# A change to a kernel

A Trainium2 kernel in raw Bass. Each change is traced through the code before it is run; then its result is given, and at the end why.

## The inputs

From the reference program:

~~~python
kernel_name = 'mk_prb_d2_jaxref_r8_3f9177'
~~~

The reference program's inputs, by name, type and shape:

~~~text
L0_attn_x: float32 [1, 2048, 128]
L0_attn_W_attn: float32 [3072, 128]
L0_attn_b_attn: float32 [3072]
L0_attn_W_proj: float32 [128, 1024]
L0_attn_b_proj: float32 [128]
L0_ffn_weight: float32 [128, 128]
L1_attn_ln1_g: float32 [128]
L1_attn_ln1_b: float32 [128]
L1_attn_Wd: float32 [128, 128]
L1_attn_bd: float32 [128]
L1_attn_Wbc: float32 [32, 128]
L1_attn_bbc: float32 [32]
L1_attn_A_log: float32 [128, 16]
L1_attn_D: float32 [128]
L1_attn_ln2_g: float32 [128]
L1_attn_ln2_b: float32 [128]
L1_attn_W1: float32 [512, 128]
L1_attn_b1: float32 [512]
L1_attn_W2: float32 [128, 512]
L1_attn_b2: float32 [128]
L1_ffn_gate_W: float32 [8, 128]
L1_ffn_w1_e: float32 [8, 128, 512]
L1_ffn_w3_e: float32 [8, 128, 512]
L1_ffn_w2_e: float32 [8, 512, 128]
L1_ffn_w1_s: float32 [8, 128, 64]
L1_ffn_w3_s: float32 [8, 128, 64]
L1_ffn_w2_s: float32 [8, 64, 128]
~~~

## The kernel

This version passes the check below. Parts that the changes do not touch are left out, as marked.

~~~python
from contextlib import ExitStack
import numpy as np
# ... lines 3 to 9 stand in the diff
ACT = mybir.ActivationFunctionType
AX_X = mybir.AxisListType.X
ds = bass.ds
P = 128
T = 2048
C = 128
H = 16
HD = 64
NP = H // 2
NT = T // P
CH = 512
NC4 = T // CH
# ... lines 22 to 29 stand in the diff
def chunks(t):
    n = P * (t + 1)
    return [(c, min(c + CH, n)) for c in range(0, n, CH)]
def units(t):
    n = P * (t + 1)
    return [(c, min(c + 2 * CH, n)) for c in range(0, n, 2 * CH)]
def first_unit(t):
    return sum(H * len(units(u)) for u in range(t))
def first_chunk(t):
    return sum(H * len(chunks(u)) for u in range(t))
def first_mask_chunk(t):
# ... lines 41 to 50 stand in the diff
        def sb(name, shape, dt=F32):
            return ctx.enter_context(nc.sbuf_tensor(name, shape, dt))
        def sem(name):
            return ctx.enter_context(nc.semaphore(name))
        wide = ctx.enter_context(nc.psum_tensor("wide", [P, 8 * CH], F32))
        banks = [wide[:, i * CH:(i + 1) * CH] for i in range(8)]
        q_dram = nc.dram_tensor("q_dram", [NP, P, T], F32).ap()
        q0_dram = nc.dram_tensor("q0_dram", [HD, T + 1], F32).ap()
        bc_dram = nc.dram_tensor("bc_dram", [2 * NS, T], F32).ap()
        row_dram = nc.dram_tensor("row_dram", [NT, T], F32).ap()
        keysT = sb("keysT", [P, NP, T])
        values = sb("values", [P, NT, H * HD])
        resT = sb("resT", [P, T])
        wpT = sb("wpT", [P, NP, C])
# ... lines 65 to 72 stand in the diff
            return region[:, at:at + n]
        waT = part(0, 3 * H * HD)
        xn = part(3072, T).rearrange("p (t c) -> p t c", t=NT)
        xnT = part(5120, T)
        q_stage = [part(7168 + CH * i, CH) for i in range(2)]
        bv_all = part(8192, H * HD)
        wsT = part(9216, C)
        wneg = part(9344, C)
# ... lines 81 to 87 stand in the diff
        zf = part(6 * T + 2 * P, P)
        y = part(6 * T + 3 * P, H * HD)
        yT = part(6 * T + 3 * P + H * HD, H * HD)
        stats = small[:, 0:96].rearrange("p (t s) -> p t s", t=NT)
        mv = small[:, 96:128].rearrange("p (t s) -> p t s", t=NT)
        rstd = small[:, 128:144]
        bqk = small[:, 144:160]
        bqn = small[:, 160:168]
        bp = small[:, 168:169]
        mins = small[:, 170:178]
        bias = small[:, 178:180]
        sums = small[:, 180:182]
        rsum = small[:, 182:184]
# ... lines 101 to 108 stand in the diff
        s_cst, s_x, s_wa, s_b, s_wp = L("s_cst"), L("s_x"), L("s_wa"), L("s_b"), L("s_wp")
        s_zero, s_mv, s_sd, s_rs, s_xn, s_xt = L("s_zero"), L("s_mv"), L("s_sd"), L("s_rs"), L("s_xn"), L("s_xt")
        s_xnT, s_bq, s_ws, s_proj, s_pa, s_pv_ev = L("s_xnT"), L("s_bq"), L("s_ws"), L("s_proj"), L("s_pa"), L("s_pv_ev")
        s_qd = [L("s_qd0"), L("s_qd1")]
# ... lines 113 to 118 stand in the diff
                 + [("k", p, c) for p in range(1, NP) for c in range(NC4)]
                 + [("v", t, c) for t in range(NT) for c in range(2)]
                 + [("s", 0, c) for c in range(NC4)])
        by_act = [n for n, x in enumerate(prods) if x[0] in "qk"]
        by_dve = [n for n, x in enumerate(prods) if x[0] in "vs"]
        def evacuated(eng, n):
            if n in by_act:
                eng.wait_ge(s_pa, by_act.index(n) + 1)
            else:
                eng.wait_ge(s_pv_ev, by_dve.index(n) + 1)
        s_zq = [L("s_zq0"), L("s_zq1")]
        s_zpad = L("s_zpad")
        s_qk = L("s_qk")
        s_ttr = L("s_ttr")
        s_mb = L("s_mb")
        s_exp = L("s_exp")
        s_tr = L("s_tr")
        s_cp = L("s_cp")
# ... lines 137 to 141 left out
        s_relu = L("s_relu")
        s_msk = L("s_msk")
        s_fmm = L("s_fmm")
        s_fcp = L("s_fcp")
        s_big = L("s_big")
        s_row = L("s_row")
# ... lines 148 to 153 stand in the diff
        s_pr = L("s_pr")
        s_res = L("s_res")
        kv = keysT[:, :, :].rearrange("p a n -> p (a n)")
        vv = values[:, :, :].rearrange("p a n -> p (a n)")
        def tiles(x):
            return x.rearrange("p (t c) -> p t c", t=NT)
# ... lines 160 to 233 left out
        def _(sp):
# ... lines 235 to 249 left out
            for i in range(NP * NC4):
# ... lines 251 to 254 left out
                if p == 0:
                    sp.dma_start(q0_dram[:, 1 + c * CH:1 + (c + 1) * CH], q_stage[i % 2][0:HD, :]).then_inc(s_q0[i % 2], 16)
            def load_zf(t):
                if t > 0:
                    sp.wait_ge(s_fqk, first_mask_chunk(t))
                sp.dma_start(zf[0:HD, :], q0_dram[:, t * P:(t + 1) * P]).then_inc(s_zf, 16)
            def load_zq(t, h, par):
                if not (t == 0 and isinstance(h, int) and h < 2):
                    prev = first_unit(t) + len(units(t)) * (h - 1)
                    if isinstance(h, int) and h < 2:
                        prev = first_unit(t) - len(units(t - 1)) * (1 - h)
                    sp.wait_ge(s_qk, prev)
                pair = h // 2 if isinstance(h, int) else (h - par) // 2
                dst = zq[par][HD * par:HD * par + HD, :]
                src = q_dram[ds(pair, 1), HD * par:HD * par + HD, t * P:(t + 1) * P]
                sp.dma_start(dst, src.rearrange("a p n -> (a p) n")).then_inc(s_zq[par], 16)
            sp.wait_ge(s_q0z, 16)
            for i in range(2):
                sp.wait_ge(s_q0[i], 16 * (NC4 // 2))
# ... lines 274 to 285 stand in the diff
                    sp.wait_ge(s_row, 16 * (t + 1))
                    if searched(t):
                        sp.wait_ge(s_fin, t)
                    if t > 0:
                        sp.wait_ge(s_fmm, first_mask_chunk(t + 1))
                    sp.dma_start(carry[0:1, 0:n], row_dram[t:t + 1, 0:n]).then_inc(s_carry, 16)
# ... lines 292 to 297 stand in the diff
                             (wbc, A["WbcT"]), (wg, A["gate_WT"]), (b2all, A["b2"].to_broadcast([P, C])),
                             (ln1g, A["ln1_g"]), (ln1b, A["ln1_b"]), (bd, A["bd"]), (dskip, A["D"]),
# ... lines 300 to 302 left out
            def weights(e, par):
                if not (isinstance(e, int) and e < 2):
                    sp.wait_ge(s_eo, NC4 * (e - 1))
                for dst, name in ((w1b[par], "w1"), (w3b[par], "w3")):
                    sp.dma_start(dst, A[name][ds(e, 1), :, :].rearrange("a p f -> (a p) f")).then_inc(s_w[par], 16)
                sp.dma_start(w2b[par], A["w2"][ds(e, 1), :, :].rearrange("a (f p) c -> (a p) f c", p=P)).then_inc(s_w[par], 16)
            def rows(n, j):
                if not (isinstance(n, int) and n < 2):
                    sp.wait_ge(s_bx, n - 1)
                sp.dma_start(rowB[j], bc_dram[ds(n, 1), :].to_broadcast([P, T])).then_inc(s_bb[j], 16)
# ... lines 313 to 339 left out
        def _(pool):
# ... lines 341 to 344 left out
            for t in range(NT):
                pen = penalty[t % 2]
# ... lines 347 to 351 left out
                nc.gpsimd.affine_select(out=pen[:, lo:lo + w], in_=pen[:, lo:lo + w], compare_op=ALU.is_ge, fill=0.0,
                                        base=P * t - 2 - lo, pattern=[[-1, w]], channel_multiplier=1).then_inc(s_msk, 1)
                pool.wait_ge(s_fcp, first_mask_chunk(t + 1))
                dg = pen[:, P * t:P * (t + 1)]
                nc.gpsimd.affine_select(out=dg, in_=dg, compare_op=ALU.is_ge, fill=BIG,
                                        base=0, pattern=[[-1, P]], channel_multiplier=1).then_inc(s_big, 1)
                if searched(t):
                    pool.wait_ge(s_fin, t)
                    nc.gpsimd.affine_select(out=dg, in_=dg, compare_op=ALU.not_equal, fill=0.0,
                                            base=0, pattern=[[-1, P]], channel_multiplier=1).then_inc(s_dg, 1)
# ... lines 362 to 373 left out
        def _(act):
# ... lines 375 to 381 left out
            for n in by_act:
                kind, p, c = prods[n]
                act.wait_ge(s_proj, n + 1)
                if kind == "q":
# ... lines 386 to 389 left out
                    nc.scalar.activation(q_stage[nq % 2], banks[n % 8][:, :], ACT.Identity,
                                         bias=bqn[:, p:p + 1], scale=-0.125).then_inc(s_pa, 1)
                    nq += 1
                else:
                    nc.scalar.activation(keysT[:, p, c * CH:(c + 1) * CH], banks[n % 8][:, :], ACT.Identity,
                                         bias=bqk[:, NP + p:NP + p + 1]).then_inc(s_pa, 1)
            def exps(t, h, par):
                n = P * (t + 1)
                act.wait_ge(s_mb, H * t + h + 1)
                if t > 0 or not isinstance(h, int) or h >= 2:
                    act.wait_ge(s_rec, H * t + h - 1)
                x = logit[par][:, 0:n]
                nc.scalar.activation(x, x, ACT.Exp, bias=bias[:, par:par + 1], scale=-1.0,
                                     accum_out=sums[:, par:par + 1]).then_inc(s_exp, 1)
            def copies(t, h):
                k = len(chunks(t))
                for c, (a, b) in enumerate(chunks(t)):
                    i = first_chunk(t) + k * h + c
                    act.wait_ge(s_tr, i + 1)
                    if t > 0 and c == 0:
                        act.wait_ge(s_pvc, first_chunk(t))
                    if not (t == 0 and isinstance(h, int) and h == 0):
                        act.wait_ge(s_pvc, i - k + 1)
                    nc.scalar.activation(probsT[:, a:b], banks[4 + c % 2][:, 0:b - a], ACT.Copy).then_inc(s_cp, 1)
            def outs(t, h, par):
                act.wait_ge(s_pvc, first_chunk(t) + len(chunks(t)) * (h + 1))
                act.wait_ge(s_rec, H * t + h + 1)
                if t > 0:
# ... lines 418 to 438 stand in the diff
                        act.wait_ge(s_pr, t)
                    nc.scalar.activation(yT[:, b * CH:(b + 1) * CH], banks[4 + b][:, :], ACT.Copy).then_inc(s_yc, 1)
            def from_banks(done, dst, first_bank, **affine):
                for b in range(NC4):
                    act.wait_ge(s_tp, done + b + 1)
                    nc.scalar.activation(dst[:, b * CH:(b + 1) * CH], banks[first_bank + b][:, :],
                                         ACT.Identity if affine else ACT.Copy, **affine).then_inc(s_te, 1)
# ... lines 446 to 457 left out
            for c in range(NC4):
                cols = slice(c * CH, (c + 1) * CH)
                act.wait_ge(s_dl, c + 1)
                nc.scalar.activation(delta[:, cols], banks[c][:, :], ACT.Identity, bias=bd).then_inc(s_z, 1)
            for c in range(NC4):
                cols = slice(c * CH, (c + 1) * CH)
                act.wait_ge(s_dl, NC4 + c + 1)
                nc.scalar.activation(bcT[0:2 * NS, cols], banks[4 + c][0:2 * NS, :], ACT.Identity,
                                     bias=bbc[0:2 * NS, :]).then_inc(s_z, 1)
# ... lines 467 to 497 left out
            for i in range(4 * NC4):
                f, c = divmod(i, NC4)
                act.wait_ge(s_ml, i + 1)
                nc.scalar.activation(hidT[:, f, c * CH:(c + 1) * CH], banks[i % 4][:, :], ACT.Gelu,
                                     bias=b1[:, f:f + 1]).then_inc(s_ga, 1)
        @block.tensor
        def _(pe):
            pe.wait_ge(s_cst, 16 * 5)
            for b in range(4):
                for i in range(4):
                    t = 4 * b + i
                    pe.wait_ge(s_xn, t + 1)
                    last = nc.tensor.transpose(banks[b][:, i * P:(i + 1) * P], xn[:, t, :], ident[:, :])
# ... lines 511 to 514 left out
            for n, (kind, p, c) in enumerate(prods):
                if n >= 8:
                    evacuated(pe, n - 8)
                cols = slice(c * CH, (c + 1) * CH)
# ... lines 519 to 522 left out
                elif kind == "v":
                    w, x = xnT[:, p * P:(p + 1) * P], waT[:, 2 * H * HD + c * CH:2 * H * HD + (c + 1) * CH]
                else:
                    w, x = wsT, xnT[:, cols]
                nc.tensor.matmul(banks[n % 8][:, :], w, x, start=True, stop=True).then_inc(s_proj, 1)
            pe.wait_ge(s_stageA, 2)
# ... lines 529 to 557 stand in the diff
                k = len(units(t))
                pair = h // 2 if isinstance(h, int) else (h - par) // 2
# ... lines 560 to 570 stand in the diff
                                            start=True, stop=True)
                    if c % 2 or c == len(chunks(t)) - 1:
                        last.then_inc(s_qk, 1)
            def weigh(t, h, par):
                k = len(chunks(t))
                base = first_chunk(t) + k * h
# ... lines 577 to 586 stand in the diff
                                                   logit[par][:, a + i * P:a + (i + 1) * P], ident[:, :])
                    last.then_inc(s_tr, 1)
                def sum_values(c):
                    a, b = chunks(t)[c]
                    pe.wait_ge(s_cp, base + c + 1)
                    if c == 0 and not (t == 0 and isinstance(h, int) and h < 2):
                        pe.wait_ge(s_y, H * t + h - 1)
                    for i in range((b - a) // P):
                        j = a // P + i
                        last = nc.tensor.matmul(banks[6 + par][:, 0:HD], probsT[:, j * P:(j + 1) * P],
                                                values[:, j, ds(h * HD, HD)], start=(j == 0), stop=(j == t))
                    last.then_inc(s_pvc, 1)
                turn(0)
                for c in range(1, k):
# ... lines 601 to 623 stand in the diff
                    for i in range(4):
# ... lines 625 to 636 stand in the diff
                        last = nc.tensor.transpose(banks[first_bank + b][:, i * P:(i + 1) * P], src(4 * b + i), ident[:, :])
                    last.then_inc(s_tp, 1)
            pe.wait_ge(s_res, NT)
            turn_tiles(lambda t: resT[:, t * P:(t + 1) * P], 0)
# ... lines 641 to 647 left out
            for t in range(NT):
                last = nc.tensor.matmul(banks[4][:, t * NE:(t + 1) * NE], x1T[:, t * P:(t + 1) * P], wg, start=True, stop=True)
            last.then_inc(s_lg, 1)
# ... lines 651 to 658 left out
            def hidden(e, par, c):
                x = x1T[:, c * CH:(c + 1) * CH]
                for f in range(4):
# ... lines 662 to 664 left out
                    cols = slice(f * P, (f + 1) * P)
                    nc.tensor.matmul(banks[2 * (m % 2)][:, :], w1b[par][:, cols], x, start=True, stop=True)
                    nc.tensor.matmul(banks[2 * (m % 2) + 1][:, :], w3b[par][:, cols], x, start=True, stop=True).then_inc(s_h, 1)
            def outputs(e, par, c):
# ... lines 669 to 671 left out
                for i in range(4):
                    for f in range(4):
                        last = nc.tensor.matmul(banks[4 + c % 2][:, i * P:(i + 1) * P], guT[c % 2][:, f, i * P:(i + 1) * P],
# ... lines 675 to 703 left out
            for c in range(NC4):
                for i in range(4):
                    t = 4 * c + i
                    for f in range(4):
                        last = nc.tensor.matmul(banks[4 + c][:, i * P:(i + 1) * P], hidT[:, f, t * P:(t + 1) * P],
# ... lines 709 to 711 left out
        def _(dve):
# ... lines 713 to 729 left out
            nc.vector.tensor_scalar(wneg, wsT, 0.0, None, ALU.is_lt).then_inc(s_bq, 1)
            dve.wait_ge(s_bq, 2)
            nc.vector.scalar_tensor_tensor(out=wsT, in0=wsT, scalar=0.0, in1=wneg, op0=ALU.is_gt, op1=ALU.subtract).then_inc(s_ws, 1)
            for i, n in enumerate(by_dve):
                kind, t, c = prods[n]
                dve.wait_ge(s_proj, n + 1)
                cols = slice(c * CH, (c + 1) * CH)
                if kind == "v":
                    nc.vector.tensor_tensor(values[:, t, cols], banks[n % 8][:, :], bv_all[:, cols], ALU.add).then_inc(s_pv_ev, 1)
                else:
                    nc.vector.scalar_tensor_tensor(out=resT[:, cols], in0=resT[:, cols], scalar=bp, in1=banks[n % 8][:, :],
                                                   op0=ALU.add, op1=ALU.add).then_inc(s_pv_ev, 1)
            dve.wait_ge(s_pv_ev, len(by_dve))
            nc.vector.memset(mins[:, 0:4], 0.0).then_inc(s_stageA, 1)
            dve.wait_ge(s_pa, len(by_act))
# ... lines 745 to 760 stand in the diff
                    nc.vector.tensor_scalar(penalty[t % 2][:, a:b], banks[c][:, 0:b - a], -1.0, 0.0,
                                            ALU.mult, ALU.max).then_inc(s_relu, 1)
# ... lines 763 to 779 stand in the diff
                                                   1.0, 3e38, ALU.add, ALU.min,
                                                   mins[:, 4 * par + c:4 * par + c + 1]).then_inc(s_ttr, 1)
                dve.wait_ge(s_ttr, base + k)
                nc.vector.tensor_reduce(bias[:, par:par + 1], mins[:, 4 * par:4 * par + k], AX_X, ALU.min).then_inc(s_mb, 1)
            def recip(t, h, par):
                dve.wait_ge(s_exp, H * t + h + 1)
# ... lines 786 to 869 stand in the diff
                    nc.vector.bn_stats(st2[:, t, :], src(t)).then_inc(s_stat, 1)
                for t in range(NT):
                    dve.wait_ge(s_stat, at + t + 1)
                    nc.vector.bn_aggr(mv2[:, t, :], st2[:, t, :]).then_inc(s_stat, 1)
                dve.wait_ge(s_stat, at + 2 * NT)
                nc.vector.tensor_scalar(sd2.rearrange("p (t o) -> p t o", o=1), mv2[:, :, 1:2], EPS, None, ALU.add).then_inc(s_stat, 1)
                dve.wait_ge(s_sq, n + 1)
                nc.vector.reciprocal(rs2, sd2).then_inc(s_stat, 1)
                dve.wait_ge(s_stat, at + STAT)
                for t in range(NT):
                    nc.vector.tensor_scalar(dst(t), src(t), mv2[:, t, 0:1], rs2[:, t:t + 1],
                                            ALU.subtract, ALU.mult).then_inc(s_ln, 1)
# ... lines 882 to 937 left out
            def add_up(e, c):
# ... lines 939 to 941 left out
                for i in range(4):
                    t = 4 * c + i
                    last = nc.vector.scalar_tensor_tensor(
# ... lines 945 to 970 left out
            nc.vector.tensor_tensor(acc, acc, x1n, ALU.add).then_inc(s_ac0, 1)
            dve.wait_ge(s_ac0, 2)
            for c in range(NC4):
                dve.wait_ge(s_m2, c + 1)
# ... lines 975 to 985 stand in the diff
    c = np.ascontiguousarray
    g = lambda n: np.asarray(x[n])
    X = g("L0_attn_x")[0]
    a = {"x": X, "xT": X.T, "W_attnT": g("L0_attn_W_attn").T, "b_qkT": g("L0_attn_b_attn")[:2 * H * HD].reshape(-1, P).T,
         "b_v": g("L0_attn_b_attn")[None, 2 * H * HD:], "W_projT": g("L0_attn_W_proj").T, "b_proj": g("L0_attn_b_proj")[:, None],
# ... lines 991 to 1013 left out
~~~

## The check

Each version is built for the chip and then run in the instruction-level simulator with its race detector on. The run must end, and the outputs must be finite and agree with the reference within bounds. A version can fail by a data race, a semaphore race, a deadlock, NaN or inf, wrong values, a read of memory that it has not written, or a refusal by the build. The simulator fills memory that was never written with NaN and refuses most reads of bytes that still belong to an earlier tile.

## Change 1, to the kernel above

~~~diff
--- before.py
+++ after.py
@@ -3,7 +3,7 @@
 import concourse.bass as bass
 from concourse import mybir
 F32 = mybir.dt.float32
-BF16 = mybir.dt.bfloat16
+U16 = mybir.dt.uint16
 F16 = mybir.dt.float16
 I32 = mybir.dt.int32
 ALU = mybir.AluOpType
@@ -22,8 +22,10 @@
 BUDGET = int(T * 0.2) - 1
 BIG = 1e30
 EPS = 1e-5
-BITS = 32
-STEPS = BITS // H
+HI_BITS = 15
+LO_BITS = 16
+BITS = HI_BITS + LO_BITS
+STEPS = 3
 NS = 16
 NE = 8
 F = 512
@@ -41,10 +43,10 @@
     return sum(len(chunks(u)) for u in range(t))
 def searched(t):
     return P * (t + 1) > BUDGET
-def all_pairs(eng, t, body):
+def pairs(eng, t, body, end):
     if t == 0:
         body(0)
-    with eng.Fori(1 if t == 0 else 0, NP - 1) as p:
+    with eng.Fori(1 if t == 0 else 0, end) as p:
         body(p)
 def build(nc, A, out):
     with ExitStack() as ctx:
@@ -65,8 +67,8 @@
         ident = sb("ident", [P, P])
         until = sb("until", [P, P])
         ones = sb("ones", [P, P])
-        bits = sb("bits", [P, BITS], I32)
-        keep3 = sb("keep3", [P, 2])
+        bits = sb("bits", [P, BITS])
+        keep3 = sb("keep3", [P, 2 + NT])
         small = sb("small", [P, 256])
         region = sb("region", [P, 14848])
         def part(at, n):
@@ -81,7 +83,9 @@
         logit = [part(T * i, T) for i in range(2)]
         probsT = part(2 * T, T)
         penalty = [part(3 * T + T * i, T) for i in range(2)]
-        equal = part(5 * T, T // 2).bitcast(BF16)
+        half = part(5 * T, T // 2).bitcast(U16)
+        flags = part(5 * T + T // 2, T // 2).bitcast(U16)
+        side = part(5 * T, T // 2).bitcast(F16)
         rank = part(5 * T + T // 2, T // 2).bitcast(F16)
         carry = part(5 * T, T)
         zq = [part(6 * T + P * i, P) for i in range(2)]
@@ -101,8 +105,10 @@
         low = small[:, 184:185]
         cand = small[:, 185:186]
         count = small[:, 186:187]
-        taken = small[:, 187:188]
+        turn_up = small[:, 187:188]
         need = small[:, 188:189]
+        upper = small[:, 189:190]
+        balance = small[:, 190:191]
         sd = small[:, 192:208]
         zero = small[:, 208:209]
         L = sem
@@ -113,6 +119,7 @@
         s_q0 = [L("s_q00"), L("s_q01")]
         s_q0z = L("s_q0z")
         s_stageA = L("s_stageA")
+        first_searched = min(t for t in range(NT) if searched(t))
         block = ctx.enter_context(nc.Block())
         prods = ([("q", 0, c) for c in range(NC4)] + [("k", 0, c) for c in range(NC4)]
                  + [("q", p, c) for p in range(1, NP) for c in range(NC4)]
@@ -148,6 +155,8 @@
         s_carry = L("s_carry")
         s_srch = L("s_srch")
         s_fin = L("s_fin")
+        s_low = L("s_low")
+        s_side = L("s_side")
         s_dg = L("s_dg")
         s_yt = L("s_yt")
         s_yc = L("s_yc")
@@ -274,12 +283,11 @@
                 sp.wait_ge(s_qd[i], 16 * (NP * NC4 // 2))
             sp.wait_ge(s_stageA, 2)
             load_zf(0)
+            load_zq(0, 0, 0)
+            load_zq(0, 1, 1)
             for t in range(NT):
                 if t + 1 < NT:
                     load_zf(t + 1)
-                load_zq(t, 0, 0)
-                load_zq(t, 1, 1)
-                if t + 1 < NT:
                     sp.wait_ge(s_big, t + 1)
                     n = P * (t + 1)
                     sp.dma_start(row_dram[t:t + 1, 0:n], penalty[t % 2][P - 1:P, 0:n]).then_inc(s_row, 16)
@@ -292,6 +300,9 @@
                 with sp.Fori(1, NP) as p:
                     load_zq(t, 2 * p, 0)
                     load_zq(t, 2 * p + 1, 1)
+                if t + 1 < NT:
+                    load_zq(t + 1, 0, 0)
+                    load_zq(t + 1, 1, 1)
             sp.wait_ge(s_res, NT)
             sp.wait_ge(s_pvc, first_chunk(NT))
             for dst, src in ((w1m, A["W1T"]), (w2m, A["W2T"].rearrange("(f p) c -> p f c", p=P)), (wd, A["WdT"]),
@@ -418,21 +429,36 @@
                     act.wait_ge(s_yt, 2 * t)
                 nc.scalar.activation(y[:, ds(h * HD, HD)], banks[6 + par][:, 0:HD], ACT.Copy,
                                      scale=rsum[:, par:par + 1]).then_inc(s_y, 1)
+            def sides(t):
+                n = P * (t + 1)
+                act.wait_ge(s_low, t - first_searched + 1)
+                nc.scalar.activation(side[:, 0:n], penalty[t % 2][:, 0:n], ACT.Sign, bias=low, scale=-1.0,
+                                     accum_out=balance).then_inc(s_side, 1)
+            exps(0, 0, 0)
             for t in range(NT):
-                exps(t, 0, 0)
-                def two_heads(p, t=t):
-                    copies(t, 2 * p)
-                    exps(t, 2 * p + 1, 1)
-                    outs(t, 2 * p, 0)
-                    copies(t, 2 * p + 1)
-                    exps(t, 2 * p + 2, 0)
-                    outs(t, 2 * p + 1, 1)
-                all_pairs(act, t, two_heads)
-                copies(t, H - 2)
-                exps(t, H - 1, 1)
-                outs(t, H - 2, 0)
+                def head(h, par, t=t):
+                    if t < 4:
+                        exps(t, h + 1, 1 - par)
+                        copies(t, h)
+                    else:
+                        copies(t, h)
+                        exps(t, h + 1, 1 - par)
+                    outs(t, h, par)
+                def two_heads(p):
+                    head(2 * p, 0)
+                    head(2 * p + 1, 1)
+                pairs(act, t, two_heads, NP - 2)
+                head(H - 4, 0)
+                copies(t, H - 3)
+                if t + 1 < NT and searched(t + 1):
+                    sides(t + 1)
+                exps(t, H - 2, 0)
+                outs(t, H - 3, 1)
+                head(H - 2, 0)
                 copies(t, H - 1)
                 outs(t, H - 1, 1)
+                if t + 1 < NT:
+                    exps(t + 1, 0, 0)
                 for b in range(2):
                     act.wait_ge(s_yt, 2 * t + b + 1)
                     if t > 0:
@@ -529,29 +555,25 @@
             pe.wait_ge(s_zpad, 2)
             def mask_scores(t):
                 pe.wait_ge(s_zf, 16 * (t + 1))
-                if t > 1:
-                    pe.wait_ge(s_ttr, first_unit(t - 1))
-                    pe.wait_ge(s_res, t - 1)
-                elif t == 1:
-                    pe.wait_ge(s_relu, 1)
+                k = len(units(t - 1)) if t > 0 else 0
                 for c, (a, b) in enumerate(chunks(t)):
+                    if t > 0 and c % 2 == 0:
+                        pe.wait_ge(s_ttr, first_unit(t - 1) + k + min(c // 2 + 1, k))
                     nc.tensor.matmul(banks[c][:, 0:b - a], zf[0:HD, :], keysT[0:HD, 0, a:b],
                                      start=True, stop=True).then_inc(s_fqk, 1)
             def mask_sums(t):
                 pe.wait_ge(s_msk, 2 * t + 2)
+                k = len(units(t - 1)) if t > 0 else 0
                 if t > 0:
                     pe.wait_ge(s_carry, 16 * t)
-                    pe.wait_ge(s_cp, first_chunk(t - 1))
-                    if t > 1:
-                        pe.wait_ge(s_yc, 2 * (t - 1))
-                base = first_mask_chunk(t)
                 for c, (a, b) in enumerate(chunks(t)):
-                    pe.wait_ge(s_fcp, base + c - 1) if base + c > 1 else None
+                    if t > 0 and c % 2 == 0:
+                        pe.wait_ge(s_ttr, first_unit(t - 1) + 2 * k + min(c // 2 + 1, k))
                     carried = min(b, P * t)
-                    last = nc.tensor.matmul(banks[4 + c % 2][:, 0:b - a], until[:, :], penalty[t % 2][:, a:b],
+                    last = nc.tensor.matmul(banks[c][:, 0:b - a], until[:, :], penalty[t % 2][:, a:b],
                                             start=True, stop=carried <= a)
                     if carried > a:
-                        last = nc.tensor.matmul(banks[4 + c % 2][:, 0:carried - a], ones[0:1, :], carry[0:1, a:carried],
+                        last = nc.tensor.matmul(banks[c][:, 0:carried - a], ones[0:1, :], carry[0:1, a:carried],
                                                 start=False, stop=True)
                     last.then_inc(s_fmm, 1)
             def scores(t, h, par):
@@ -560,11 +582,15 @@
                 pe.wait_ge(s_zq[par], 16 * (NP * t + pair + 1))
                 for c, (a, b) in enumerate(chunks(t)):
                     if isinstance(h, int) and h == 0:
-                        if c == 0:
-                            if t > 0:
-                                pe.wait_ge(s_ttr, first_unit(t))
-                                pe.wait_ge(s_res, t)
-                            pe.wait_ge(s_relu, first_mask_chunk(min(t + 2, NT)))
+                        if t == 0:
+                            pe.wait_ge(s_fcp, 1)
+                        elif c % 2 == 0:
+                            before = len(units(t - 1))
+                            pe.wait_ge(s_ttr, first_unit(t) - before + min(c // 2 + 1, before))
+                    elif isinstance(h, int) and h == 2 and t + 1 < NT:
+                        pe.wait_ge(s_relu, first_mask_chunk(t + 1) + c + 1)
+                    elif isinstance(h, int) and h == 3 and t + 1 < NT:
+                        pe.wait_ge(s_fcp, first_mask_chunk(t + 1) + c + 1)
                     elif c % 2 == 0:
                         pe.wait_ge(s_ttr, first_unit(t) + k * (h - 1) + c // 2 + 1)
                     last = nc.tensor.matmul(banks[c][:, 0:b - a], zq[par], keysT[:, ds(pair, 1), a:b].rearrange("p a n -> p (a n)"),
@@ -577,10 +603,8 @@
                 pe.wait_ge(s_exp, H * t + h + 1)
                 def turn(c):
                     a, b = chunks(t)[c]
-                    if c == 0:
-                        pe.wait_ge(s_fcp, first_mask_chunk(min(t + 2, NT)))
-                        if t > 0:
-                            pe.wait_ge(s_yc, 2 * t)
+                    if c == 0 and t > 0:
+                        pe.wait_ge(s_yc, 2 * t)
                     pe.wait_ge(s_cp, base + c if c == 0 and k % 2 else base + c - 1) if k > 1 or t > 0 or not isinstance(h, int) or h > 0 else None
                     for i in range((b - a) // P):
                         last = nc.tensor.transpose(banks[4 + c % 2][:, i * P:(i + 1) * P],
@@ -601,23 +625,7 @@
                     turn(c)
                     sum_values(c - 1)
                 sum_values(k - 1)
-            mask_scores(0)
-            mask_sums(0)
-            for t in range(NT):
-                if t + 1 < NT:
-                    mask_scores(t + 1)
-                scores(t, 0, 0)
-                if t + 1 < NT:
-                    mask_sums(t + 1)
-                def two_heads(p, t=t):
-                    scores(t, 2 * p + 1, 1)
-                    weigh(t, 2 * p, 0)
-                    scores(t, 2 * p + 2, 0)
-                    weigh(t, 2 * p + 1, 1)
-                all_pairs(pe, t, two_heads)
-                scores(t, H - 1, 1)
-                weigh(t, H - 2, 0)
-                weigh(t, H - 1, 1)
+            def turn_outputs(t):
                 pe.wait_ge(s_y, H * (t + 1))
                 pe.wait_ge(s_cp, first_chunk(t + 1))
                 for b in range(2):
@@ -625,12 +633,42 @@
                         k = 4 * b + i
                         last = nc.tensor.transpose(banks[4 + b][:, i * P:(i + 1) * P], y[:, k * P:(k + 1) * P], ident[:, :])
                     last.then_inc(s_yt, 1)
-                pe.wait_ge(s_ttr, first_unit(t + 1))
+            def project(t):
                 pe.wait_ge(s_yc, 2 * (t + 1))
+                if t > 0:
+                    pe.wait_ge(s_res, t)
                 for k in range(NP):
-                    last = nc.tensor.matmul(banks[0][:, 0:P], wpT[:, k, :], yT[:, k * P:(k + 1) * P],
+                    last = nc.tensor.matmul(banks[6][:, P:2 * P], wpT[:, k, :], yT[:, k * P:(k + 1) * P],
                                             start=(k == 0), stop=(k == NP - 1))
                 last.then_inc(s_pr, 1)
+            mask_scores(0)
+            mask_sums(0)
+            scores(0, 0, 0)
+            scores(0, 1, 1)
+            for t in range(NT):
+                if t > 0:
+                    project(t - 1)
+                if t + 1 < NT:
+                    mask_scores(t + 1)
+                scores(t, 2, 0)
+                weigh(t, 0, 0)
+                if t + 1 < NT:
+                    mask_sums(t + 1)
+                scores(t, 3, 1)
+                weigh(t, 1, 1)
+                with pe.Fori(1, NP - 1) as p:
+                    scores(t, 2 * p + 2, 0)
+                    weigh(t, 2 * p, 0)
+                    scores(t, 2 * p + 3, 1)
+                    weigh(t, 2 * p + 1, 1)
+                if t + 1 < NT:
+                    scores(t + 1, 0, 0)
+                weigh(t, H - 2, 0)
+                weigh(t, H - 1, 1)
+                if t + 1 < NT:
+                    scores(t + 1, 1, 1)
+                turn_outputs(t)
+            project(NT - 1)
             def turn_tiles(src, first_bank):
                 for b in range(NC4):
                     for i in range(4):
@@ -745,16 +783,10 @@
             nc.vector.memset(mins[:, 4:8], 0.0).then_inc(s_stageA, 1)
             for i in range(2):
                 dve.wait_ge(s_qd[i], 16 * (NP * NC4 // 2))
-            srch = [0]
-            def step(ins, base=0):
-                srch[0] += 1
-                ins.then_inc(s_srch, 1)
-                dve.wait_ge(s_srch, base + srch[0])
             def mask_relu(t):
                 for c, (a, b) in enumerate(chunks(t)):
                     dve.wait_ge(s_fqk, first_mask_chunk(t) + c + 1)
                     if c == 0 and t >= 2:
-                        dve.wait_ge(s_ttr, first_unit(t - 1))
                         dve.wait_ge(s_row, 16 * (t - 1))
                         if searched(t - 2):
                             dve.wait_ge(s_dg, t - 2 - first_searched + 1)
@@ -763,17 +795,17 @@
             def mask_copy(t):
                 for c, (a, b) in enumerate(chunks(t)):
                     dve.wait_ge(s_fmm, first_mask_chunk(t) + c + 1)
-                    nc.vector.tensor_copy(penalty[t % 2][:, a:b], banks[4 + c % 2][:, 0:b - a]).then_inc(s_fcp, 1)
+                    nc.vector.tensor_copy(penalty[t % 2][:, a:b], banks[c][:, 0:b - a]).then_inc(s_fcp, 1)
             def logits(t, h, par):
                 k = len(units(t))
                 base = first_unit(t) + k * h
-                if not (t == 0 and isinstance(h, int) and h < 2):
+                for c, (a, b) in enumerate(units(t)):
                     g = len(chunks(t))
-                    at = first_chunk(t) + g * (h - 1) if not (isinstance(h, int) and h < 2) else \
-                        (first_chunk(t) - len(chunks(t - 1)) if h == 0 else first_chunk(t))
-                    dve.wait_ge(s_tr, at)
-                    dve.wait_ge(s_exp, H * t + h - 1)
-                for c, (a, b) in enumerate(units(t)):
+                    if not (isinstance(h, int) and h < 2):
+                        dve.wait_ge(s_tr, first_chunk(t) + g * (h - 2) + min(2 * c + 2, g))
+                    elif t > 0:
+                        g = len(chunks(t - 1))
+                        dve.wait_ge(s_tr, first_chunk(t) - g * (2 - h) + min(2 * c + 2, g))
                     dve.wait_ge(s_qk, base + c + 1)
                     nc.vector.memset(mins[:, 4 * par + 2 + c:4 * par + 3 + c], 0.0)
                     nc.vector.tensor_tensor_reduce(logit[par][:, a:b], wide[:, a:b], penalty[t % 2][:, a:b],
@@ -786,84 +818,138 @@
                 if not (t == 0 and isinstance(h, int) and h < 2):
                     dve.wait_ge(s_y, H * t + h - 1)
                 nc.vector.reciprocal(rsum[:, par:par + 1], sums[:, par:par + 1]).then_inc(s_rec, 1)
-            PER = 4
-            def search(t, i, base):
+            PER = 3
+            AT_FIRST = 2
+            AT_HALF = 6
+            AT_LAST = 2
+            FIN = 5
+            STEP_SUM = AT_FIRST + PER * BITS + AT_HALF + AT_LAST + FIN
+            def search_base(t):
+                return STEP_SUM * sum(searched(u) for u in range(t))
+            def keep(t):
+                return keep3[:, 0:1] if t == first_searched else keep3[:, 1:2]
+            def halves(t):
+                both = penalty[t % 2][:, 0:P * (t + 1)].bitcast(U16).rearrange("p (n two) -> p n two", two=2)
+                return both[:, :, 0:1].rearrange("p n a -> p (n a)"), both[:, :, 1:2].rearrange("p n a -> p (n a)")
+            def search_first(t):
                 n = P * (t + 1)
+                dve.wait_ge(s_big, t + 1)
+                dve.wait_ge(s_fmm, first_mask_chunk(t + 1))
+                nc.vector.tensor_copy(half[:, 0:n], halves(t)[1]).then_inc(s_srch, 1)
+                nc.vector.memset(cand, float(1 << (HI_BITS - 1))).then_inc(s_srch, 1)
+                dve.wait_ge(s_srch, search_base(t) + AT_FIRST)
+            def search(t, i):
+                n = P * (t + 1)
+                at = search_base(t) + AT_FIRST + PER * i
+                if not isinstance(i, int) or i >= HI_BITS:
+                    at = at + (AT_HALF if i_in_lower(i) else 0)
+                nc.vector.tensor_scalar(flags[:, 0:n], half[:, 0:n], cand, None, ALU.is_lt, ALU.add, accum_out=count).then_inc(s_srch, 1)
+                dve.wait_ge(s_srch, at + 1)
+                nc.vector.tensor_scalar(turn_up, count, keep(t), -0.5, ALU.is_lt, ALU.add).then_inc(s_srch, 1)
+                dve.wait_ge(s_srch, at + 2)
+                nc.vector.scalar_tensor_tensor(out=cand, in0=turn_up, scalar=bits[:, ds(i, 1)], in1=cand, op0=ALU.mult, op1=ALU.add).then_inc(s_srch, 1)
+                dve.wait_ge(s_srch, at + 3)
+            lower_half = [False]
+            def i_in_lower(i):
+                return i >= HI_BITS if isinstance(i, int) else lower_half[0]
+            def search_half(t):
+                n = P * (t + 1)
+                at = search_base(t) + AT_FIRST + PER * HI_BITS
+                nc.vector.tensor_scalar(upper, cand, -0.5, None, ALU.add).then_inc(s_srch, 1)
+                dve.wait_ge(s_srch, at + 1)
+                nc.vector.tensor_copy(low.bitcast(U16)[:, 1:2], upper).then_inc(s_srch, 1)
+                nc.vector.tensor_scalar(flags[:, 0:n], half[:, 0:n], upper, 65535.0, ALU.is_gt, ALU.mult).then_inc(s_srch, 1)
+                dve.wait_ge(s_srch, at + 3)
+                nc.vector.scalar_tensor_tensor(out=half[:, 0:n], in0=half[:, 0:n], scalar=upper, in1=halves(t)[0],
+                                               op0=ALU.is_equal, op1=ALU.mult).then_inc(s_srch, 1)
+                dve.wait_ge(s_srch, at + 4)
+                nc.vector.tensor_tensor(half[:, 0:n], half[:, 0:n], flags[:, 0:n], ALU.max).then_inc(s_srch, 1)
+                nc.vector.memset(cand, float(1 << (LO_BITS - 1))).then_inc(s_srch, 1)
+                dve.wait_ge(s_srch, at + 6)
+            def search_last(t):
+                at = search_base(t) + AT_FIRST + PER * BITS + AT_HALF
+                nc.vector.tensor_scalar(upper, cand, -0.5, None, ALU.add).then_inc(s_srch, 1)
+                dve.wait_ge(s_srch, at + 1)
+                nc.vector.tensor_copy(low.bitcast(U16)[:, 0:1], upper).then_inc(s_srch, 1)
+                dve.wait_ge(s_srch, at + 2)
+                nc.vector.memset(need, 0.0).then_inc(s_low, 1)
+            def rank_equals(t):
+                n = P * (t + 1)
+                at = search_base(t + 1) - FIN
+                dve.wait_ge(s_side, t - first_searched + 1)
+                nc.vector.tensor_scalar(rank[:, 0:n], side[:, 0:n], 0.0, None, ALU.is_equal).then_inc(s_srch, 1)
+                dve.wait_ge(s_srch, at + 1)
+                nc.vector.tensor_tensor_scan(rank[:, 0:n], rank[:, 0:n], rank[:, 0:n], 0.0, ALU.add, ALU.max).then_inc(s_srch, 1)
+                dve.wait_ge(s_srch, at + 2)
+            def prune(t):
+                n = P * (t + 1)
+                at = search_base(t + 1) - FIN + 2
+                nc.vector.tensor_tensor(need, rank[:, n - 1:n], balance, ALU.subtract).then_inc(s_srch, 1)
+                dve.wait_ge(s_srch, at + 1)
+                nc.vector.tensor_scalar(need, need, 0.5, keep3[:, 2 + t:3 + t], ALU.mult, ALU.add).then_inc(s_srch, 1)
+                dve.wait_ge(s_srch, at + 2)
+                nc.vector.scalar_tensor_tensor(out=rank[:, 0:n], in0=rank[:, 0:n], scalar=need, in1=side[:, 0:n],
+                                               op0=ALU.is_gt, op1=ALU.subtract).then_inc(s_srch, 1)
+                dve.wait_ge(s_srch, at + 3)
                 pen = penalty[t % 2][:, 0:n]
-                keep = keep3[:, 0:1] if t == first_searched else keep3[:, 1:2]
-                at = base + PER * i
-                nc.vector.tensor_tensor(cand.bitcast(I32), low.bitcast(I32), bits[:, ds(i, 1)], ALU.bitwise_or).then_inc(s_srch, 1)
-                dve.wait_ge(s_srch, at + 1)
-                nc.vector.tensor_scalar(equal[:, 0:n], pen, cand, None, ALU.is_lt, ALU.add, accum_out=count).then_inc(s_srch, 1)
-                dve.wait_ge(s_srch, at + 2)
-                nc.vector.scalar_tensor_tensor(out=taken, in0=count, scalar=keep, in1=cand, op0=ALU.is_lt, op1=ALU.mult).then_inc(s_srch, 1)
-                dve.wait_ge(s_srch, at + 3)
-                nc.vector.tensor_tensor(low, low, taken, ALU.max).then_inc(s_srch, 1)
-                dve.wait_ge(s_srch, at + 4)
-            FIN = 6
-            def prune(t, base):
-                n = P * (t + 1)
-                pen = penalty[t % 2][:, 0:n]
-                keep = keep3[:, 0:1] if t == first_searched else keep3[:, 1:2]
-                e, r = equal[:, 0:n], rank[:, 0:n]
-                nc.vector.tensor_scalar(e, pen, low, None, ALU.is_lt, ALU.add, accum_out=count).then_inc(s_srch, 1)
-                dve.wait_ge(s_srch, base + 1)
-                nc.vector.tensor_scalar(need, count, -1.0, keep, ALU.mult, ALU.add).then_inc(s_srch, 1)
-                nc.vector.tensor_scalar(e, pen, low, None, ALU.is_equal).then_inc(s_srch, 1)
-                dve.wait_ge(s_srch, base + 3)
-                nc.vector.tensor_tensor_scan(r, e, e, 0.0, ALU.add, ALU.max).then_inc(s_srch, 1)
-                dve.wait_ge(s_srch, base + 4)
-                nc.vector.scalar_tensor_tensor(out=r, in0=r, scalar=need, in1=e, op0=ALU.is_gt, op1=ALU.mult).then_inc(s_srch, 1)
-                dve.wait_ge(s_srch, base + 5)
-                nc.vector.scalar_tensor_tensor(out=e, in0=pen, scalar=low, in1=r, op0=ALU.is_gt, op1=ALU.add).then_inc(s_srch, 1)
-                dve.wait_ge(s_srch, base + 6)
-                dve.wait_ge(s_row, 16 * (t + 1)) if t + 1 < NT else None
-                nc.vector.scalar_tensor_tensor(out=pen, in0=e, scalar=BIG, in1=pen, op0=ALU.mult, op1=ALU.add).then_inc(s_fin, 1)
-            first_searched = min(t for t in range(NT) if searched(t))
-            def per_tile(t):
-                return 1 + PER * BITS + FIN if searched(t) else 0
+                if t + 1 < NT:
+                    dve.wait_ge(s_row, 16 * (t + 1))
+                nc.vector.scalar_tensor_tensor(out=pen, in0=rank[:, 0:n], scalar=BIG, in1=pen, op0=ALU.mult, op1=ALU.max).then_inc(s_fin, 1)
             mask_relu(0)
             mask_copy(0)
+            dve.wait_ge(s_big, 1)
             for t in range(NT):
-                look = t + 1 < NT and searched(t + 1)
-                base = sum(per_tile(u) for u in range(t + 1))
-                if t + 1 < NT:
-                    mask_relu(t + 1)
-                dve.wait_ge(s_big, t + 1)
+                ahead = t + 1 < NT
+                look = ahead and searched(t + 1)
                 if searched(t):
                     dve.wait_ge(s_dg, t - first_searched + 1)
+                def slot(h, par, first_step=None, t=t):
+                    if first_step is not None:
+                        for i in range(STEPS):
+                            search(t + 1, first_step + i)
+                    logits(t, h, par)
+                    recip(t, h - 1, 1 - par)
                 logits(t, 0, 0)
-                if t + 1 < NT:
+                slot(1, 1)
+                if t > 0:
+                    dve.wait_ge(s_pr, t)
+                    cols = slice((t - 1) * P, t * P)
+                    nc.vector.tensor_tensor(resT[:, cols], resT[:, cols], banks[6][:, P:2 * P], ALU.add).then_inc(s_res, 1)
+                if ahead:
+                    mask_relu(t + 1)
+                slot(2, 0)
+                if ahead:
                     mask_copy(t + 1)
+                slot(3, 1)
                 if look:
-                    dve.wait_ge(s_big, t + 2)
-                    nc.vector.memset(low, 0.0).then_inc(s_srch, 1)
-                    dve.wait_ge(s_srch, base + 1)
-                def two_heads(p, t=t, look=look, base=base):
-                    for par in range(2):
-                        if look:
-                            for i in range(STEPS):
-                                search(t + 1, 2 * STEPS * p + STEPS * par + i, base + 1)
-                        logits(t, 2 * p + 1 + par, 1 - par)
-                        recip(t, 2 * p + par, par)
-                all_pairs(dve, t, two_heads)
+                    search_first(t + 1)
+                lower_half[0] = False
+                with dve.Fori(2, 4) as p:
+                    slot(2 * p, 0, 2 * STEPS * p - 4 * STEPS if look else None)
+                    slot(2 * p + 1, 1, 2 * STEPS * p - 3 * STEPS if look else None)
+                slot(8, 0, 4 * STEPS if look else None)
                 if look:
-                    for i in range(STEPS):
-                        search(t + 1, BITS - 2 * STEPS + i, base + 1)
-                logits(t, H - 1, 1)
-                recip(t, H - 2, 0)
+                    search_half(t + 1)
+                slot(9, 1, 5 * STEPS if look else None)
+                lower_half[0] = True
+                with dve.Fori(5, 7) as p:
+                    slot(2 * p, 0, 2 * STEPS * p - 4 * STEPS if look else None)
+                    slot(2 * p + 1, 1, 2 * STEPS * p - 3 * STEPS if look else None)
                 if look:
-                    for i in range(STEPS):
-                        search(t + 1, BITS - STEPS + i, base + 1)
-                    prune(t + 1, base + 1 + PER * BITS)
-                elif t + 1 < NT:
-                    nc.vector.memset(taken, 0.0).then_inc(s_fin, 1)
-                if t == 0:
-                    pass
+                    search(t + 1, BITS - 1)
+                    search_last(t + 1)
+                slot(14, 0)
+                if look:
+                    rank_equals(t + 1)
+                slot(15, 1)
+                if look:
+                    prune(t + 1)
+                elif ahead:
+                    nc.vector.memset(need, 0.0).then_inc(s_fin, 1)
                 recip(t, H - 1, 1)
-                dve.wait_ge(s_pr, t + 1)
-                cols = slice(t * P, (t + 1) * P)
-                nc.vector.tensor_tensor(resT[:, cols], resT[:, cols], banks[0][:, 0:P], ALU.add).then_inc(s_res, 1)
+            dve.wait_ge(s_pr, NT)
+            cols = slice((NT - 1) * P, NT * P)
+            nc.vector.tensor_tensor(resT[:, cols], resT[:, cols], banks[6][:, P:2 * P], ALU.add).then_inc(s_res, 1)
             def layer_norm(n, src, dst):
                 at = STAT * n
                 for t in range(NT):
@@ -975,11 +1061,13 @@
                 part4 = acc[:, 4 * c:4 * c + 4, :]
                 nc.vector.tensor_tensor(part4, part4, banks[4 + c][:, :].rearrange("p (t c) -> p t c", t=4), ALU.add).then_inc(s_o, 1)
 def constants():
-    bits = np.zeros((P, BITS), np.int32)
-    bits[:, :31] = 1 << np.arange(30, -1, -1, dtype=np.int32)
-    keep = np.full((P, 2), BUDGET, np.float32)
+    bits = np.concatenate([2.0 ** np.arange(n - 1, -1, -1) for n in (HI_BITS, LO_BITS)])
+    bits = np.broadcast_to(bits.astype(np.float32), (P, BITS))
+    keep = np.full((P, 2 + NT), BUDGET, np.float32)
     t3 = BUDGET // P
     keep[:, 0] = np.minimum(BUDGET, t3 * P + np.arange(P) + 1)
+    for t in range(NT):
+        keep[:, 2 + t] = keep[:, 0 if t == t3 else 1] - P * (t + 1) / 2
     return {"c_ident": np.eye(P, dtype=np.float32), "c_until": np.triu(np.ones((P, P), np.float32)),
             "c_ones": np.ones((P, P), np.float32), "c_bits": bits, "c_keep": keep}
 def layout(x):
~~~

### Trace

1. Inventory in diff order.
 - Constants: 15 high and 16 low search bits, 3 steps per slot; float `bits`; `keep3` widened to 2+NT.
 - `half`/`side` and `flags`/`rank` share the `carry` area; `small` columns 187 to 190 renamed or added; new `s_low`, `s_side`.
 - SP: next tile's `zq` loads move ahead of its row DMA.
 - ACT: new `sides`, head order, early `exps(t+1,0)`.
 - PE: mask sums move from banks 4/5 to banks 0-3; projection moves from bank 0 to `banks[6][:, P:2*P]` and is delayed by a tile; waits rewritten.
 - DVE: `mask_copy`, `logits`, the search, `prune` and the tile loop are rewritten; the per-tile `s_big` wait is gone.
 - Host constants follow.

2. Does the search cover each bit once? BUDGET is 408, so `first_searched` is 3. Slots 4 to 8 start at 0, 3, 6, 9, 12 and end at 14. Slot 9 takes 15 to 17, slots 10 to 13 start at 18, 21, 24, 27, and `search(t+1, BITS-1)` takes 30. All 31 are covered.

3. Is the bisection right? `cand` starts at 2^14, the first step moves by 0.5*2^14, and the last high step moves by 0.5. Subtracting 0.5 gives the largest accepted integer. The low part starts at 2^15 with the same rule. Greater high halves become 65535, smaller ones 0, equal ones their low half. All values are below 2^24, exact in the fp32 that the Trainium skill's VectorE page gives for integer operands.

4. Do the `s_srch` counts agree? First: 2. Each step: 3. `search_half`: six increments (wait `at + 6`). `search_last`: two. Finish: 2 + 3 = 5. `STEP_SUM` is 2+93+6+2+5 = 108. A middle symbolic trip, i=18, adds `AT_HALF` through `lower_half[0] = True`. Counts agree.

5. Is `prune` right? Side is +1 below, 0 equal, -1 above. Balance is less minus greater, so (equals - balance)/2 + keep - n/2 equals keep - less. Below gives rank 0 or -1, dropped ties give 1, above gives 1 or 2; times BIG, then max with `pen`. Ranks up to 2048 fit fp16. Values hold.

6. Who writes `low` before `sides` reads it? Halfword 1 in `search_half`, halfword 0 in `search_last`, both waited before `s_low`. `side` overwrites `half` only after that. `carry` DMA for the following tile waits `s_fin`, and `search_first` waits `s_fmm`. The shared area is ordered.

7. Can the row DMA deadlock with `prune`? For tile t+1 it needs `load_zq(t+1,1,1)`, which needs head 15 scored, which needs `logits(t,14)`. That precedes `prune` on DVE. No cycle.

8. Are banks 0-3 safe? `mask_scores(t+1)` waits for head 1's units, `scores(t,2)` for `s_relu`, `mask_sums(t+1)` for head 2's units, `scores(t,3)` for `s_fcp`. At t=3 tile 4 has two chunks but `scores(3,3)` waits only for one. Bank 1 is next written by `scores(4,0)`, after `s_ttr` of head 15, which DVE increments after the copy. That closes.

9. Is bank 6 safe? For t<15 `scores(t,2)` needs `s_relu` of a `mask_relu` issued after the `resT` addition, so `weigh(t,0)` writes bank 6 later. At t=15 that branch is skipped: `scores(15,2)` waits only `s_zq` and `s_ttr` of head 1, before DVE's `nc.vector.tensor_tensor(resT[:, cols], resT[:, cols], banks[6][:, P:2 * P], ALU.add)`. The `s_exp`, `s_cp` and `s_y` waits of `weigh(15,0)` do not need that addition either. PE's write to columns 0:64 and DVE's read of columns 128:256 of the bank are unordered. The Trainium skill's PSUM page states that a matmul write and a VectorE read of one bank and quadrant collide even on disjoint columns. Whether they overlap depends on timing.

10. What did the removed `dve.wait_ge(s_big, t + 1)` protect? The pool runs `affine_select(out=dg, in_=dg, ... fill=BIG ...)` with `.then_inc(s_big, 1)` after `s_fcp` of that tile. The new code waits `dve.wait_ge(s_big, 1)` once before the loop. For searched tiles, t>=3, `search_first` waits `s_big` and the loop waits `s_dg`. Tile 0 has the single wait.

11. What covers tile 1? In iteration 0 `look` is false, so no `search_first(1)` runs. In iteration 1 `searched(1)` is false, so no `s_dg` wait. DVE's `logits(1,0)` reads `penalty[1][:, 0:256]`; the pool rewrites `penalty[1][:, 128:256]` on the way to `s_big` = 2.

12. Could another engine carry `s_big` = 2 to DVE? `logits(1,0)` waits `s_tr` (heads of tile 0) and `s_qk` from `scores(1,0)`. PE there waits `s_zq` and `s_ttr`; SP issues `load_zq(1,0,0)` before its own `s_big` 2 wait in iteration 1. `mask_sums(1)` waited `s_msk` 4, which the pool raises before the BIG fill. ACT's `s_exp` and `s_y` depend on PE and DVE only. `mask_relu(2)`, after `logits(1,1)`, needs only `s_fqk` and the row DMA of tile 0. No path exists.

13. Tile 2 repeats it: `logits(2,0)` reads `penalty[0][:, 0:384]` while the fill for `s_big` = 3 on columns 256:384 is unordered with it. The pool has many slots of time to finish, so values would probably be right, but nothing orders the pair.

14. Weighing: the search arithmetic and its counts hold, and no cycle was found. The missing edge at tiles 1 and 2 is an overlap of the same bytes on every schedule as far as ordering goes, and is met long before the bank 6 pair at tile 15. Both are of the same kind. The forecast is a data race reported on `penalty` in tile 1.

Verdict before the run: it fails with a data race (chance of passing: 12 in 100).

### Result

The version failed with a data race.

~~~text
RaceCondition: Single-core race (core 0)
WRITE(region) without proper synchronization with prior op WRITE(region) which is Pool instruction #6, but this WRITE is only synchronized with Pool instructions through #5. The current op is SDMA packets on HWDGE queue of SP (qSPDynamicHW) engines 0,1,2,3,4,5,6,7,8,9,10,11,12,13,14,15 (#50 on engine 0).
Prior Instruction I-983 :  PL Memset wait:S[s_stageA]>=2 out=[dt.float32@region_set+12288:[[14848, 128], [1, 128]]] mode=Const constant=0  update:S[s_zpad]++1
Current Instruction I-142 :  SP DMACopy out=[dt.float32@region_set+12288:[[14848, 64], [1, 128]]] in=[dt.float32@q_dram_set:[[2048, 64], [1, 128]]] queue=qSPDynamicHW mode=Copy oob_is_err=True cce_op=AluOpType.bypass single_packet=False ant_dge_precooked=False  update:S[s_zq0]+=16
~~~

## Trying a fix

The message sets SP's `q_dram` load, counted on `s_zq0`, against the Pool memset I-983 of the same 128 columns at region offset 12288, `zq[0]`, which increments `s_zpad`. SP is ordered only through Pool instruction #5. Both ops need just `s_stageA` 2. Before the change `load_zf(1)` came first; its `s_fqk` wait follows PE's `pe.wait_ge(s_zpad, 2)`. Moving `load_zq(0, 0, 0)` and `load_zq(0, 1, 1)` ahead of the loop lost that borrowed order, so the memset can erase loaded queries. SP must wait for `s_zpad` itself; this keeps the early loads. The same slip, an order lost when lines moved, stands in steps 10 to 13 (`s_big` in tiles 1 and 2) and step 9 (bank 6 at tile 15); both are mended too.

~~~diff
--- before.py
+++ after.py
@@ -284,4 +284,5 @@
             sp.wait_ge(s_stageA, 2)
             load_zf(0)
+            sp.wait_ge(s_zpad, 2)
             load_zq(0, 0, 0)
             load_zq(0, 1, 1)
@@ -652,4 +653,6 @@
                     mask_scores(t + 1)
                 scores(t, 2, 0)
+                if t > 0:
+                    pe.wait_ge(s_res, t)
                 weigh(t, 0, 0)
                 if t + 1 < NT:
@@ -898,6 +901,6 @@
             mask_relu(0)
             mask_copy(0)
-            dve.wait_ge(s_big, 1)
             for t in range(NT):
+                dve.wait_ge(s_big, t + 1)
                 ahead = t + 1 < NT
                 look = ahead and searched(t + 1)
~~~

SP now follows both pads, whose count of 2 PE already uses. DVE follows each BIG fill, which needs only the `mask_copy` of the previous iteration. PE writes bank 6 after the `resT` addition, which needs `project(t - 1)` and head 1's scores, both issued earlier on PE, so no cycle appears. The risk is a further unordered pair among the rewritten waits or in left-out lines; passing is more likely than not. Chance of passing: 70 in 100.

The patched version passed the check.

The run confirms that the patched version passes the check; it was not run on a chip. The `s_zpad` wait cures the reported race. The `s_big` and `s_res` waits were not tested alone. "Both ops need just `s_stageA` 2" is false: SP also waited `s_q0z`, `s_q0` and `s_qd`. "Needs only the `mask_copy`" is false: Pool first passes earlier `s_fin` waits. At tile 15 the overlap of `weigh(15, 0)` with the addition is given up.

## Why change 1 failed

Two writes of the same bytes from different queues need an ordering between them, whichever is meant to land last. The message reports two such writes without one, and the Trainium skill's overview calls unsynced concurrent access a real hazard. Before the change, SP inherited the order through PE from a wait in `load_zf(1)`. On a chip a late memset could wipe the loaded rows; whether the timing permits it was not run.

The trace in hindsight. The outcome was reached by a wrong cause: step 14's "a data race reported on `penalty` in tile 1" names another pair. Step 1 is false where it says that the next tile's loads "move ahead of its row DMA": they already preceded it, and now also precede the `load_zf` call that used to come first. The trace never examined the lost `s_fqk` wait. Step 1 is also slightly off on the `small` columns: 188, `need`, is unchanged, while 187 is renamed and 189 and 190 are added. Steps 10 to 13, the missing `s_big` edge, and step 9's bank 6 pair are consistent with the printed code, and the patched version orders both. The results settle neither doubt: the first run stopped earlier, and no run left either pair open with the `zq` fault mended.

To carry over. When a change moves a DMA earlier in its queue, list the waits it now precedes and follow what each carried transitively, especially a one-time zeroing by another engine of the same buffer.
